# A change to a kernel

A Trainium2 kernel in raw Bass. Each change is traced through the code before it is run; then its result is given, and at the end why.

## The inputs

From the reference program:

~~~python
kernel_name = 'mk_macaron_d1_jaxref_r8_a09fb3'
_drawn_inputs = setup_inputs
def setup_inputs(seed: int=0):
    np.random.seed(seed)
    _w = jnp.asarray
    def _L0_attn_setup():
        import jax, jax.numpy as jnp
        import numpy as np
        HIDDEN = 256
        HEADS = 16
        HEAD_DIM = HIDDEN // HEADS
        NEG = -10000000000.0
        key = jax.random.key(seed)
        k1, k2, k3 = jax.random.split(key, 3)
        x = jax.random.normal(k1, (2, 256, HIDDEN), dtype=jnp.float32)
        w_qkv = jax.random.normal(k2, (HIDDEN, 3 * HIDDEN), dtype=jnp.float32) / np.sqrt(HIDDEN)
        w_out = jax.random.normal(k3, (HIDDEN, HIDDEN), dtype=jnp.float32) / np.sqrt(HIDDEN)
        return {'x': x, 'w_qkv': w_qkv, 'w_out': w_out}
    _L0_attn_in = _L0_attn_setup()
    def _L0_ffn_setup():
        import jax, jax.numpy as jnp
        import numpy as np
        B, S, H, E, I, TOPK = (1, 128, 256, 16, 128, 2)
        SCALE = 1.0
        key = jax.random.key(seed)
        k0, k1, k2, k3 = jax.random.split(key, 4)
        hidden_states = jax.random.normal(k0, (B, S, H), dtype=jnp.float32)
        gate_w = jax.random.normal(k1, (E, H), dtype=jnp.float32) * 0.02
        gate_up_proj = jax.random.normal(k2, (E, H, 2 * I), dtype=jnp.float32) / np.sqrt(H)
        down_proj = jax.random.normal(k3, (E, I, H), dtype=jnp.float32) / np.sqrt(I)
        return {'hidden_states': hidden_states, 'gate_w': gate_w, 'gate_up_proj': gate_up_proj, 'down_proj': down_proj}
    _L0_ffn_in = _L0_ffn_setup()
    _d = {'L0_attn_x': _L0_attn_in['x'], 'L0_attn_w_qkv': _L0_attn_in['w_qkv'], 'L0_attn_w_out': _L0_attn_in['w_out'], 'L0_ffn_gate_w': _L0_ffn_in['gate_w'], 'L0_ffn_gate_up_proj': _L0_ffn_in['gate_up_proj'], 'L0_ffn_down_proj': _L0_ffn_in['down_proj']}
    _x0 = _d['L0_attn_x']
    _d['L0_attn_x'] = jax.random.normal(jax.random.fold_in(jax.random.key(seed), 1), (16, 256, 256), dtype=_x0.dtype)
    del _x0
    return _d
def setup_inputs(seed=0):
    import zlib
    import numpy as np
    out = dict(_drawn_inputs(seed))
    spreads = {}
    factors = {}
    for name, (base, spread) in spreads.items():
        noise = np.random.default_rng([zlib.crc32(name.encode()), seed]).standard_normal(out[name].shape)
        drawn = base * np.exp(spread * noise) if base else spread * noise
        out[name] = jnp.asarray(drawn.astype(out[name].dtype))
    for name, factor in factors.items():
        out[name] = (out[name] * factor).astype(out[name].dtype)
    return out
~~~

## The kernel

This version passes the check below. Parts that the changes do not touch are left out, as marked.

~~~python
import concourse.bass as bass
from concourse import mybir
from contextlib import ExitStack
F32 = mybir.dt.float32
BF16 = mybir.dt.bfloat16
F16 = mybir.dt.float16
U32 = mybir.dt.uint32
I32 = mybir.dt.int32
ALU = mybir.AluOpType
ACT = mybir.ActivationFunctionType
AX = mybir.AxisListType
P = 128
def macaron_block(nc, x_in, w_qkv, w_out, gate_w, gate_up, down, out, stages=("ffn", "attn", "ffn")):
    B, S, H = x_in.shape
    NT = B * S // P
    HC = H // P
    E = gate_w.shape[0]
    I = down.shape[1]
    TOPK = 2
    EW = 32
    NE_T = B * S * TOPK // P + E
    RING = 4
    NK = NE_T // RING
    LOADS = 4
    LATE = 8
    PLACES = 8
    EPS = 1e-5
    HEADS, D = 16, H // 16
    NEG = -1e30
    SLOTS = 7
    VW = 32
    G = HEADS // 4
    NF = stages.count("ffn")
    x_tiles = x_in.rearrange("b (n p) h -> p (b n) h", p=P)
    out_tiles = out.rearrange("b (n p) h -> p (b n) h", p=P)
    normed = nc.dram_tensor("normed", [NT * P, H], F32).ap()
    grouped_out = nc.dram_tensor("grouped_out", [NE_T * P, H], F32).ap()
    ctx = ExitStack()
    with ctx:
        def sb(name, shape, dt=F32):
            return ctx.enter_context(nc.sbuf_tensor(name, shape, dt))
        def sem(name):
            return ctx.enter_context(nc.semaphore(name))
        bank = [ctx.enter_context(nc.psum_tensor(f"bank{i}", [P, 512], F32)) for i in range(8)]
        shared = sb("shared", [P, 4 * HEADS * S // 2])
        taken = [0]
        def lay(n, dims, **sizes):
            taken[0] += n
            assert taken[0] <= 4 * HEADS * S // 2
            return shared[:, taken[0] - n:taken[0]].rearrange(dims, **sizes)
        x_sb = sb("x_sb", [P, NT, H])
        wgu_sb = sb("wgu_sb", [P, E, HC, 2 * I])
# ... lines 53 to 74 left out
        rstd = sb("rstd", [P, NT])
        xnT = shared[:, NT * E:NT * E + 2 * RING * HC * P].rearrange("p (i r c n) -> p i r c n", i=2, r=RING, c=HC)
        logitsT = sb("logitsT", [P, 2, P])
        rows = shared[:, 5 * NT * E:5 * NT * E + 2 * RING * H].rearrange("p (i r h) -> p i r h", i=2, r=RING)
        prob = lay(NT * E, "p (t e) -> p t e", e=E)
        top = [sb(f"top{k}", [P, NT]) for k in range(TOPK)]
        eq = lay(NT * E, "p (t e) -> p t e", e=E)
        cand = lay(NT * E, "p (t e) -> p t e", e=E)
        first = sb("first", [P, NT])
        pick = [lay(NT * E, "p (t e) -> p t e", e=E) for k in range(TOPK)]
        rest = lay(NT * E, "p (t e) -> p t e", e=E)
        picks = sb("picks", [P, NT, E], BF16)
        wsum = sb("wsum", [P, NT])
        wrec = sb("wrec", [P, NT])
        weight = sb("weight", [P, NT, TOPK])
        tot = lay(E * NT, "p (e t) -> p e t", e=E)
        cum = lay(E * NT, "p (e t) -> p e t", e=E)
        more = lay(E * NT, "p (e t) -> p e t", e=E)
        ntile = sb("ntile", [P, E])
        end = sb("end", [P, E])
        begin = sb("begin", [P, E])
        slot_e = more
        slot_t = lay(NT * E, "p (t e) -> p t e", e=E)
        slot_f = sb("slot_f", [P, NT, TOPK])
        slot = sb("slot", [P, NT, TOPK], U32)
        part_u = sb("part_u", [P, NT, TOPK], U32)
        tile_u = sb("tile_u", [P, NT, TOPK], U32)
        part_of = sb("part_of", [P, NT, TOPK])
        tile_of = sb("tile_of", [P, NT, TOPK])
        minus_part = sb("minus_part", [P, NT])
        is_part = lay(PLACES * P // 2, "p (r n) -> p r n", r=PLACES).bitcast(F16)
        is_tile = lay(PLACES * NE_T // 2, "p (r n) -> p r n", r=PLACES).bitcast(F16)
        source = sb("source", [P, NE_T], U32)
        distance = lay(PLACES // TOPK * P // 2, "p (r n) -> p r n", r=PLACES // TOPK).bitcast(F16)
        past = sb("past", [NE_T, E])
        passed = sb("passed", [NE_T, 1])
        place = sb("place", [P, 1])
        eid = sb("eid", [1, NE_T], I32)
        wqk = sb("wqk", [P, HC, 2, 2, P])
        wv = sb("wv", [P, HC, H])
        wout_sb = sb("wout_sb", [P, HC, H])
        ident_b = sb("ident_b", [P, P], BF16)
        future = sb("future", [P, 4, P], BF16)
        an = sb("an", [P, 2, H])
        anT = sb("anT", [P, HC, S])
        BUFS = 3
        ROWS = SLOTS * D
        parts = sb("parts", [P, 2, 3, 2 * S], BF16)
        left = sb("left", [P, 2, 2 * S])
        half = HEADS * S // 2
        spare = sb("spare", [P, 2 * half])
        qT, kT = ([(shared[:, (2 * a + i) * half:(2 * a + i + 1) * half] if i < 2 else spare[:, a * half:(a + 1) * half])
                   .bitcast(BF16).rearrange("p (h n) -> p h n", h=HEADS) for i in range(BUFS)] for a in range(2))
        wqk_in = spare[:, 0:HC * 2 * H].rearrange("p (c f) -> p c f", c=HC)
        v_sb = [sb(f"v_sb{i}", [P, 2, HEADS, VW]) for i in range(2)]
        mx = sb("mx", [P, 2, HEADS])
        nleft = sb("nleft", [P, 2, HEADS])
        nmax = sb("nmax", [P, 2, 3 * HEADS], BF16)
        nmaxT = sb("nmaxT", [3 * HEADS, S], BF16)
        moment = sb("moment", [P, 2, 2, 2])
        pr0 = [sb(f"pr0_{i}", [P, 4, S]) for i in range(2)]
        pr1 = [sb(f"pr1_{i}", [P, 4, P]) for i in range(2)]
        oT = sb("oT", [P, HEADS // 4, S])
        rsum = sb("rsum", [P, 2, HEADS])
        attT = sb("attT", [P, 2, HC, P])
        gathered_rows = sb("gathered_rows", [P, RING, TOPK, H])
        got = [[gathered_rows[:, r, k, :] for k in range(TOPK)] for r in range(RING)]
        xe = lay(RING * H, "p (r h) -> p r h", r=RING)
        xeT = sb("xeT", [P, 2, HC, P])
        att = xeT[:, :, :, :].rearrange("p u c n -> p u (c n)")
        silu = sb("silu", [P, 2, I])
        hid = sb("hid", [P, 2, I])
        hidT = sb("hidT", [P, 2, P])
        ye = shared[:, 0:RING * H].rearrange("p (r h) -> p r h", r=RING)
        mix = sb("mix", [P, 2, H])
        late = shared[:, 0:LATE * TOPK * H].rearrange("p (r k h) -> p r k h", r=LATE, k=TOPK)
        x_loaded = [sem(f"x_loaded{c}") for c in range(LOADS)]
        gw_loaded = sem("gw_loaded")
        wgu_loaded = sem("wgu_loaded")
        wd_loaded = sem("wd_loaded")
        consts = sem("consts")
        const_step = sem("const_step")
        gwT_made = sem("gwT_made")
        gwT_ready = sem("gwT_ready")
        halves_ready = sem("halves_ready")
        step = sem("step")
        stored = sem("stored")
        act_turn = sem("act_turn")
        pool_turn = sem("pool_turn")
        def ffn_sems(f):
            names = ["ln_step", "var_ready", "rstd_ready", "xn_ready", "xn_transposed", "xnT_ready", "logitsT_done",
                     "logitsT_ready", "logits_done", "prob_ready", "picks_ready", "counts_done", "passed_ready",
                     "passed_transposed", "eid_ready", "onehot_ready", "minus_part_ready", "distance_ready",
                     "second_ready", "source_done", "source_ready", "xe_transposed", "xeT_ready",
                     "gu_done", "silu_ready", "hid_ready", "hid_transposed", "hidT_ready", "down_done", "ye_ready"]
            names += ["stats_done"] if f == 0 else []
            names += ["mix_ready", "x_done"] if f == NF - 1 else []
            rings = {"xn_stored": 2, "xe_loaded": RING, "ye_stored": RING, "gathered": LATE if f == NF - 1 else 0}
            found = {n: sem(f"{n}_f{f}") for n in names}
            found.update({n: [sem(f"{n}{r}_f{f}") for r in range(many)] for n, many in rings.items()})
            return found
        at = {n: sem(f"{n}_at") for n in (
            "ones_set", "wqk_ready", "ln_step", "moment_ready", "var_ready", "rstd_ready", "mix_ready", "mixed", "gathered0", "gathered1",
            "gathered2", "gathered3", "an_ready", "an_transposed", "anT_ready", "qk_done", "hi_ready", "left_ready",
            "mid_ready", "low_ready", "stacked_q", "stacked_k", "v_done", "v_ready", "score_done", "max_ready", "nmax_step",
# ... lines 180 to 184 left out
        att_consts = sem("att_consts")
        ffn = [ffn_sems(f) for f in range(NF)]
        count = [0]
        def link(dve, ins):
            count[0] += 1
            ins.then_inc(step, 1)
            dve.wait_ge(step, count[0])
        def later(eng, s, b, per, n):
            if isinstance(b, int) and per * b + n <= 0:
                return
            eng.wait_ge(s, b * per + n)
        def exists(j):
            return not isinstance(j, int) or 0 <= j < NE_T
        block = ctx.enter_context(nc.Block())
        FETCH, MIX, MOMENTS, ROOT, NORM, Q, K, V = "fetch", "mix", "moments", "root", "norm", "q", "k", "v"
        HI_Q, HI_K, LEFT_Q, LEFT_K = "hi q", "hi k", "left q", "left k"
        MID_Q, MID_K, LOW_Q, LOW_K = "mid q", "mid k", "low q", "low k"
        SCORE, MAX, T, MASK, PV, UN, TR, PR = "score", "max", "scoreT", "mask", "pv", "untranspose", "transpose", "project"
        PE_TURN = [(-1, SCORE, 3), (-2, T, 5), (-2, T, 6), (-1, SCORE, 4), (-2, PV, 0), (-1, SCORE, 5), (-2, T, 7),
# ... lines 204 to 208 left out
        ACT_TURN = [(12, MID_Q, 0), (12, HI_K, 0), (10, T, 0), (10, T, 1), (10, T, 2), (10, T, 3), (10, T, 4),
# ... lines 210 to 212 left out
        DVE_TURN = [(17, SCORE, 7), (20, MIX, 0), (17, SCORE, 8), (17, SCORE, 9), (18, LOW_K, 0), (20, MOMENTS, 0),
# ... lines 214 to 216 left out
        POOL_TURN = [(8, FETCH, 2), (3, MASK, 10), (3, MASK, 11), (8, FETCH, 3), (7, ROOT, 0), (9, FETCH, 0),
                     (4, MASK, 1), (4, MASK, 2), (4, MASK, 4), (4, MASK, 5), (9, FETCH, 1), (4, MASK, 7), (4, MASK, 8)]
        SP_TURN = [(0, HI_Q, 0), (0, MID_Q, 0), (0, LOW_Q, 0), (0, HI_K, 0), (0, MID_K, 0), (0, LOW_K, 0), (-1, MAX, 0)]
        def batches(steps, part):
            for i in range(-max(o for o, _, _ in steps), B - min(o for o, _, _ in steps)):
                for o, kind, n in steps:
                    if 0 <= i + o < B:
                        part(kind, n, i + o)
        bankA, bankB, bankC = bank[5], bank[6], bank[7]
        OF = {Q: 0, HI_Q: 0, LEFT_Q: 0, MID_Q: 0, LOW_Q: 0, K: 1, HI_K: 1, LEFT_K: 1, MID_K: 1, LOW_K: 1}
        SLOT_OF = {HI_Q: (0, 3, 4), MID_Q: (1, 5), LOW_Q: (2, 6), HI_K: (0, 5, 6), MID_K: (1, 3), LOW_K: (2, 4)}
        def after(eng, s, n):
            if n > 0:
                eng.wait_ge(s, n)
        def score_of(n):
            return (0, 4 * n, 4) if n < G else (1, 2 * (n - G), 2)
        def scoreT_of(n):
            g, i = n // 3, n % 3
            return (0, 4 * g + 2 * i, 2) if i < 2 else (1, 4 * g, 4)
        def attn_pool(pool):
            def part(kind, n, b):
                if kind == FETCH:
                    t, j = b * 2 + n // TOPK, n % TOPK
                    r = t % RING
                    if j == 0:
                        after(pool, at["mixed"], t - RING + 1)
                    nc.gpsimd.indirect_dma_start(got[r][j], None, grouped_out, bass.IndirectOffsetOnAxis(slot[:, t, j:j + 1], 0))\
                        .then_inc(at[f"gathered{r}"], 16)
                if kind == ROOT:
                    after(pool, at["var_ready"], b + 1)
                    ts = slice(2 * b, 2 * b + 2)
                    nc.gpsimd.tensor_tensor(rstd[:, ts], var[:, ts], minus_half[:, 0:2], ALU.pow).then_inc(at["rstd_ready"], 1)
                if kind == MASK:
                    g, second = n // 3, n % 3 == 2
                    after(pool, at["exp_ready"], 3 * G * b + n + 1)
                    pool.sem_inc(pool_turn, 1)
                    m = (pr1 if second else pr0)[g % 2][:, :, 0:P]
                    nc.gpsimd.affine_select(out=m, in_=m, compare_op=ALU.is_ge, fill=0.0, base=0,
                                            pattern=[[0, 4], [1, P]], channel_multiplier=-1).then_inc(at["masked"], 1)
            batches(POOL_TURN, part)
        def attn_sync(sp):
            def part(kind, n, b):
                if kind == MAX:
                    after(sp, at["nmaxT_ready"], b + 1)
                    after(sp, at["scoreT_done"], 3 * G * (b - BUFS + 1))
                    sp.dma_start(qT[b % BUFS][ROWS:ROWS + 3, :, :], nmaxT[:, :]).then_inc(at["maxed"], 16)
                else:
                    x = OF[kind]
                    ready = {HI_Q: "hi_ready", HI_K: "hi_ready", MID_Q: "mid_ready", MID_K: "mid_ready"}
                    i = {HI_Q: 0, HI_K: 0, MID_Q: 1, MID_K: 1, LOW_Q: 2, LOW_K: 2}[kind]
                    after(sp, at[ready[kind] if kind in ready else "low_ready"], 2 * b + x + 1)
                    after(sp, at["scoreT_done"], 3 * G * (b - BUFS + 1))
                    if b < BUFS:
                        after(sp, at["ones_set"], 1)
                    for slot_no in SLOT_OF[kind]:
                        dst = (qT, kT)[x][b % BUFS][slot_no * D:(slot_no + 1) * D, :, :]
                        sp.dma_start(dst.rearrange("d (h e) n -> d h (e n)", e=2), parts[:, x, i, :])\
                            .then_inc(at[("stacked_q", "stacked_k")[x]], 16)
            batches(SP_TURN, part)
        def attn_tensor(pe):
            pe.wait_ge(at["wqk_ready"], 2 * HC)
            pe.wait_ge(wv_loaded, 16)
            pe.wait_ge(wout_loaded, 16)
            pe.wait_ge(att_consts, 4)
            def part(kind, n, b):
                if kind == NORM:
                    after(pe, at["an_ready"], 2 * b + 2)
                    after(pe, at["left_ready"], 2 * b)
                    for u in range(2):
                        for c in range(HC):
                            last = nc.tensor.transpose(bankA[:, c * S + u * P:c * S + (u + 1) * P],
                                                       an[:, u, c * P:(c + 1) * P], ident[:, :])
                    last.then_inc(at["an_transposed"], 1)
                elif kind in (Q, K):
                    x, dst = OF[kind], (bankB, bankA)[OF[kind]]
                    after(pe, at["anT_ready"], b + 1)
                    if kind == Q:
                        after(pe, at["v_ready"], b)
                    for e in range(2):
                        for c in range(HC):
                            last = nc.tensor.matmul(dst[:, e * S:(e + 1) * S], wqk[:, c, x, e, :], anT[:, c, :],
                                                    start=(c == 0), stop=(c == HC - 1))
                    last.then_inc(at["qk_done"], 1)
                elif kind == V:
                    after(pe, at["left_ready"], 2 * b + 1)
                    for u in range(2):
                        for c in range(HC):
                            last = nc.tensor.matmul(bankB[:, u * H:(u + 1) * H], anT[:, c, u * P:(u + 1) * P], wv[:, c, :],
                                                    start=(c == 0), stop=(c == HC - 1))
                    last.then_inc(at["v_done"], 1)
                elif kind == SCORE:
# ... lines 308 to 313 left out
                    dst, w = bank[3 + n % 2], P * (u + 1)
                    q, k = qT[b % BUFS], kT[b % BUFS]
                    for i in range(nh):
                        nc.tensor.matmul(dst[:, i * w:(i + 1) * w], q[0:ROWS, h0 + i, u * P:(u + 1) * P], k[0:ROWS, h0 + i, 0:w],
                                         start=(i == 0), stop=False, skip_group_check=True)
                    diag = dst[:, :].rearrange("p (h k) -> p h k", k=w)[:, :, u * P:(u + 1) * P]
# ... lines 320 to 327 left out
                elif kind == T:
# ... lines 329 to 333 left out
                    elif n == 2:
                        after(pe, at["attT_ready"], 2 * b)
                    else:
                        after(pe, at["exp_ready"], 3 * G * b + n - 2)
                    dst, w = bank[n % 3], S - kt * P
                    q, k = qT[b % BUFS], kT[b % BUFS]
                    for i in range(nh):
                        h = h0 + i
                        last = nc.tensor.matmul(dst[:, i * w:(i + 1) * w], k[0:ROWS + 3, h, kt * P:(kt + 1) * P],
                                                q[0:ROWS + 3, h, kt * P:S], start=(i == 0), stop=(i == nh - 1),
                                                skip_group_check=True)
                    last.then_inc(at["scoreT_done"], 1)
                elif kind == PV:
# ... lines 347 to 352 left out
                    for kt in range(2):
                        for j in range(4):
                            rhs = pr0[n % 2][:, j, :] if kt == 0 else pr1[n % 2][:, j, :]
                            last = nc.tensor.matmul(bankC[j * VW:(j + 1) * VW, cols + kt * P:cols + S],
                                                    v_sb[b % 2][:, kt, 4 * n + j, :], rhs, start=(kt == 0), stop=(kt == 1),
# ... lines 358 to 378 left out
        def attn_scalar(act):
            act.wait_ge(wqk_loaded, 16)
            for x in range(2):
                for c in range(HC):
                    nc.scalar.activation(wqk[:, c, x, :, :].rearrange("p e (d h) -> p e d h", d=D),
                                         wqk_in[:, c, x * H:(x + 1) * H].rearrange("p (h e d) -> p e d h", e=2, d=D),
                                         ACT.Copy, scale=1.0 if x else 1.0 / float(D) ** 0.5).then_inc(at["wqk_ready"], 1)
            def part(kind, n, b):
                if kind == NORM:
                    after(act, at["an_transposed"], b + 1)
                    after(act, at["v_done"], b)
                    nc.scalar.copy(anT[:, :, :].rearrange("p c n -> p (c n)"), bankA[:, :]).then_inc(at["anT_ready"], 1)
                elif kind in (HI_Q, HI_K):
                    x = OF[kind]
                    after(act, at["qk_done"], 2 * b + x + 1)
                    after(act, at[("stacked_q", "stacked_k")[x]], 16 * SLOTS * b)
                    nc.scalar.copy(parts[:, x, 0, :], (bankB, bankA)[x][:, :]).then_inc(at["hi_ready"], 1)
                elif kind in (MID_Q, MID_K):
                    x = OF[kind]
                    after(act, at["left_ready"], 2 * b + x + 1)
                    nc.scalar.copy(parts[:, x, 1, :], left[:, x, :]).then_inc(at["mid_ready"], 1)
                elif kind == V:
                    after(act, at["v_done"], b + 1)
                    after(act, at["pv_done"], G * (b - 1))
                    nc.scalar.copy(v_sb[b % 2][:, :, :, 0:D], bankB[:, :].rearrange("p (u h d) -> p u h d", u=2, d=D))\
                        .then_inc(at["v_ready"], 1)
                elif kind == PV:
                    after(act, at["pv_done"], G * b + n + 1)
                    nc.scalar.copy(oT[:, n, :], bankC[:, n % 2 * S:(n % 2 + 1) * S]).then_inc(at["oT_ready"], 1)
                elif kind == MAX:
                    after(act, at["nmax_transposed"], b + 1)
                    after(act, at["maxed"], 16 * b)
                    nc.scalar.copy(nmaxT[:, :], bank[3][:, :].bitcast(BF16)[0:3 * HEADS, 0:S]).then_inc(at["nmaxT_ready"], 1)
                elif kind == T:
                    kt, h0, nh = scoreT_of(n)
                    g = n // 3
                    after(act, at["scoreT_done"], 3 * G * b + n + 1)
                    if n % 3 == 0:
                        after(act, at["pv_done"], G * b + g - 1)
                    dst = pr1[g % 2][:, :, :] if kt else pr0[g % 2][:, h0 % 4:h0 % 4 + 2, :]
                    nc.scalar.activation(dst.rearrange("p h n -> p (h n)"), bank[n % 3][:, :], ACT.Exp).then_inc(at["exp_ready"], 1)
                elif kind == TR:
                    after(act, at["att_transposed"], 2 * b + n + 1)
                    nc.scalar.copy(attT[:, n, :, :].rearrange("p c n -> p (c n)"), (bankC, bank[2])[n][:, 0:H]).then_inc(at["attT_ready"], 1)
            batches(ACT_TURN, part)
        def attn_vector(dve):
            for r in range(RING):
                dve.wait_ge(ffn[0]["ye_stored"][r], 16 * NK)
            dve.wait_ge(at["wqk_ready"], 2 * HC)
            for i in range(BUFS):
                last = nc.vector.memset(kT[i][ROWS // 32 * 32:P, :, :], 1.0)
            last.then_inc(at["ones_set"], 1)
            def part(kind, n, b):
                if kind == MIX:
                    for u in range(2):
                        t = b * 2 + u
                        r = t % RING
                        after(dve, at[f"gathered{r}"], 16 * TOPK * (t // RING + 1))
                        nc.vector.scalar_tensor_tensor(out=mix[:, u, :], in0=got[r][0], scalar=weight[:, t, 0:1],
                                                       in1=x_sb[:, t, :], op0=ALU.mult, op1=ALU.add).then_inc(at["mix_ready"], 1)
                    for u in range(2):
                        t = b * 2 + u
                        after(dve, at["mix_ready"], t + 1)
                        nc.vector.scalar_tensor_tensor(out=x_sb[:, t, :], in0=got[t % RING][1], scalar=weight[:, t, 1:2],
                                                       in1=mix[:, u, :], op0=ALU.mult, op1=ALU.add).then_inc(at["mixed"], 1)
                elif kind == MOMENTS:
                    for u in range(2):
                        after(dve, at["mixed"], 2 * b + u + 1)
                        row_stats(b * 2 + u).then_inc(at["ln_step"], 1)
                    for u in range(2):
                        after(dve, at["ln_step"], 2 * b + u + 1)
                        nc.vector.bn_aggr(moment[:, b % 2, u, :], stats[:, b * 2 + u, :]).then_inc(at["moment_ready"], 1)
                    after(dve, at["moment_ready"], 2 * b + 2)
                    nc.vector.tensor_scalar(var[:, 2 * b:2 * b + 2], moment[:, b % 2, :, 1], EPS, None, ALU.add)\
                        .then_inc(at["var_ready"], 1)
                elif kind == NORM:
                    after(dve, at["rstd_ready"], b + 1)
                    after(dve, at["an_transposed"], b)
                    for u in range(2):
                        t = b * 2 + u
                        nc.vector.tensor_scalar(an[:, u, :], x_sb[:, t, :], moment[:, b % 2, u, 0:1], rstd[:, t:t + 1],
                                                ALU.subtract, ALU.mult).then_inc(at["an_ready"], 1)
                elif kind in (LEFT_Q, LEFT_K):
                    x = OF[kind]
                    after(dve, at["hi_ready"], 2 * b + x + 1)
                    nc.vector.tensor_tensor(left[:, x, :], (bankB, bankA)[x][:, :], parts[:, x, 0, :], ALU.subtract)\
# ... lines 465 to 500 left out
            batches(DVE_TURN, part)
        def ffn_sync(sp, f):
            s = ffn[f]
            def store_normed(i, k):
                sp.wait_ge(s["xn_ready"], (k * 2 + i + 1) * RING)
                sp.dma_start(normed.rearrange("(n p) h -> p n h", p=P)[:, bass.ds((k * 2 + i) * RING, RING), :],
                             rows[:, i, :, :]).then_inc(s["xn_stored"][i], 16)
            def store(r, k):
                sp.wait_ge(s["ye_ready"], k * RING + r + 1)
                sp.dma_start(grouped_out[bass.ds((k * RING + r) * P, P), :], ye[:, r, :]).then_inc(s["ye_stored"][r], 16)
            with sp.Fori(0, NT // RING // 2) as k:
                for i in range(2):
                    store_normed(i, k)
            if f == 0:
                for g in range(0, E, 4):
                    if g == 4:
                        sp.dma_start(wqk_in, w_qkv.rearrange("(c p) f -> p c f", p=P)[:, :, 0:2 * H]).then_inc(wqk_loaded, 16)
                        sp.dma_start(wv[:, :, :], w_qkv.rearrange("(c p) f -> p c f", p=P)[:, :, 2 * H:3 * H]).then_inc(wv_loaded, 16)
                        sp.dma_start(wout_sb[:, :, :], w_out.rearrange("(c p) f -> p c f", p=P)).then_inc(wout_loaded, 16)
                    for c in range(HC):
                        sp.dma_start(wgu_sb[:, g:g + 4, c, :],
                                     gate_up[g:g + 4, c * P:(c + 1) * P, :].rearrange("e p f -> p e f")).then_inc(wgu_loaded, 16)
                    sp.dma_start(wd_sb[:, g:g + 4, :], down[g:g + 4].rearrange("e i h -> i e h")).then_inc(wd_loaded, 16)
            with sp.Fori(0, NK) as k:
                for r in range(RING):
                    store(r, k)
        @block.sync
        def _(sp):
            step_ = NT // LOADS
            for c in range(LOADS):
                sp.dma_start(x_sb[:, c * step_:(c + 1) * step_, :], x_tiles[:, c * step_:(c + 1) * step_, :]).then_inc(x_loaded[c], 16)
            for n, st in enumerate(stages):
                if st == "ffn":
                    ffn_sync(sp, stages[:n].count("ffn"))
                else:
                    attn_sync(sp)
            s = ffn[NF - 1]
            with sp.Fori(0, NT // 2) as k:
                sp.wait_ge(s["x_done"], k * 2 + 2)
                sp.dma_start(out_tiles[:, bass.ds(k * 2, 2), :], x_sb[:, bass.ds(k * 2, 2), :]).then_inc(stored, 16)
            sp.wait_ge(stored, 16 * (NT // 2))
        def ffn_pool(pool, f):
            s = ffn[f]
            def inverse_root(c):
                pool.wait_ge(s["var_ready"], c + 1)
                w = NT // LOADS
                nc.gpsimd.tensor_tensor(rstd[:, c * w:(c + 1) * w], var[:, c * w:(c + 1) * w], minus_half[:, :], ALU.pow)\
                    .then_inc(s["rstd_ready"], 1)
            for c in range(LOADS):
                inverse_root(c)
            def fetch(j):
                r = j % RING
                if j >= RING:
                    pool.wait_ge(s["xe_transposed"], j - RING + 1)
                nc.gpsimd.indirect_dma_start(xe[:, r, :], None, normed,
                                             bass.IndirectOffsetOnAxis(source[:, j:j + 1], 0)).then_inc(s["xe_loaded"][r], 16)
            pool.wait_ge(s["xn_transposed"], NT)
            for q in range(2):
                pool.wait_ge(s["xn_stored"][q], 16 * (NT // RING // 2))
            pool.wait_ge(s["source_ready"], 1)
            for j in range(NE_T):
                fetch(j)
            for r in range(RING):
                pool.wait_ge(s["ye_stored"][r], 16 * NK)
            if f < NF - 1:
                return
            for t in range(NT):
                if t >= LATE:
                    pool.wait_ge(s["x_done"], t - LATE + 1)
                for j in range(TOPK):
                    nc.gpsimd.indirect_dma_start(late[:, t % LATE, j, :], None, grouped_out,
                                                 bass.IndirectOffsetOnAxis(slot[:, t, j:j + 1], 0)).then_inc(s["gathered"][t % LATE], 16)
        @block.gpsimd
        def _(pool):
            nc.gpsimd.memset(ident[:, :], 0.0).then_inc(const_step, 1)
            nc.gpsimd.memset(tri[:, :], 1.0).then_inc(const_step, 1)
            nc.gpsimd.memset(seg[:, :, :], 1.0).then_inc(const_step, 1)
            pool.wait_ge(const_step, 3)
            nc.gpsimd.affine_select(out=ident[:, :], in_=ident[:, :], compare_op=ALU.not_equal, fill=1.0,
                                    base=0, pattern=[[-1, P]], channel_multiplier=1).then_inc(consts, 1)
            nc.gpsimd.affine_select(out=tri[:, :], in_=tri[:, :], compare_op=ALU.is_gt, fill=0.0,
                                    base=0, pattern=[[1, P]], channel_multiplier=-1).then_inc(consts, 1)
            nc.gpsimd.memset(seg[:, :, 0:1], 0.0).then_inc(consts, 1)
            nc.gpsimd.memset(ones[:, :], 1.0).then_inc(consts, 1)
            nc.gpsimd.memset(one_e[:, :], 1.0).then_inc(consts, 1)
            nc.gpsimd.iota(rev[:, :], [[-1, E]], base=E, channel_multiplier=0,
                           allow_small_or_imprecise_dtypes=True).then_inc(consts, 1)
            nc.gpsimd.iota(thr[:, :], [[P, NT]], base=0, channel_multiplier=0,
                           allow_small_or_imprecise_dtypes=True).then_inc(consts, 1)
            nc.gpsimd.iota(tile_no[:, :], [[1, NE_T]], base=0, channel_multiplier=0,
                           allow_small_or_imprecise_dtypes=True).then_inc(consts, 1)
            nc.gpsimd.iota(lane[:, :], [[1, P]], base=0, channel_multiplier=0,
                           allow_small_or_imprecise_dtypes=True).then_inc(consts, 1)
            nc.gpsimd.iota(token[:, :], [[P, NT]], base=-NT * P // 2, channel_multiplier=1,
                           allow_small_or_imprecise_dtypes=True).then_inc(consts, 1)
            nc.gpsimd.memset(minus_half[:, :], -0.5).then_inc(consts, 1)
            nc.gpsimd.iota(place[:, :], [[1, 1]], base=0, channel_multiplier=1,
                           allow_small_or_imprecise_dtypes=True).then_inc(consts, 1)
            pool.wait_ge(consts, 12)
            nc.gpsimd.memset(ident_b[:, :], 0.0).then_inc(const_step, 1)
            nc.gpsimd.memset(future[:, :, :], 0.0).then_inc(const_step, 1)
            for i in range(2):
                nc.gpsimd.memset(v_sb[i][:, :, :, :], 0.0).then_inc(const_step, 1)
            pool.wait_ge(const_step, 7)
            nc.gpsimd.affine_select(out=ident_b[:, :], in_=ident_b[:, :], compare_op=ALU.not_equal, fill=1.0,
                                    base=0, pattern=[[-1, P]], channel_multiplier=1).then_inc(att_consts, 1)
            nc.gpsimd.affine_select(out=future[:, :, :], in_=future[:, :, :], compare_op=ALU.is_ge, fill=NEG,
                                    base=0, pattern=[[0, 4], [-1, P]], channel_multiplier=1).then_inc(att_consts, 1)
            for i in range(2):
                nc.gpsimd.memset(v_sb[i][:, :, :, D:D + 1], 1.0).then_inc(att_consts, 1)
            for n, st in enumerate(stages):
                if st == "ffn":
                    ffn_pool(pool, stages[:n].count("ffn"))
                else:
                    attn_pool(pool)
        def ffn_tensor(pe, f):
            s = ffn[f]
            def route_transposes(i, k):
                for r in range(RING):
                    pe.wait_ge(s["xn_ready"], k * RING + r + 1)
                    later(pe, s["xnT_ready"], k, RING, r - RING + 1)
                    for c in range(HC):
                        last = nc.tensor.transpose(bank[r][:, c * P:(c + 1) * P], rows[:, i, r, c * P:(c + 1) * P], ident[:, :])
                    last.then_inc(s["xn_transposed"], 1)
            def route_logits(i, k):
                pe.wait_ge(s["xnT_ready"], (k + 1) * RING)
                later(pe, s["logitsT_ready"], k, 1, 0)
                for c in range(HC):
                    for r in range(RING):
                        last = nc.tensor.matmul(bank[4][r * EW:(r + 1) * EW, 0:P], gwT[:, c, :], xnT[:, i, r, c, :],
                                                start=(c == 0), stop=(c == HC - 1), skip_group_check=True)
                last.then_inc(s["logitsT_done"], 1)
            ROUNDS = NT // RING
            for k in range(ROUNDS + 1):
# ... lines 635 to 639 left out
                if k > 1 or k == ROUNDS:
                    for q in ([k - 2] if k < ROUNDS else [k - 2, k - 1]):
                        pe.wait_ge(s["logitsT_ready"], q + 1)
                        nc.tensor.transpose(bank[5 + q // 4][:, q % 4 * P:(q % 4 + 1) * P], logitsT[:, q % 2, :], ident[:, :])\
# ... lines 644 to 650 left out
            def place_tokens(k, r, first, last):
                pe.wait_ge(s["onehot_ready"], k * PLACES + r + 1)
                if r % TOPK:
                    pe.wait_ge(s["second_ready"], k * (PLACES // TOPK) + r // TOPK + 1)
                nc.tensor.matmul(bank[5][:, 0:NE_T], is_part[:, r, :], is_tile[:, r, :], start=first, stop=last,
                                 skip_group_check=True).then_inc(s["source_done"], 1)
# ... lines 657 to 664 left out
            def transpose_in(r, k, loaded):
                u = r % 2
                j = k * RING + r
                pe.wait_ge(s["xe_loaded"][r], 16 * loaded)
                for c in range(HC):
                    last = nc.tensor.transpose(bank[u][:, c * P:(c + 1) * P], xe[:, r, c * P:(c + 1) * P], ident[:, :])
                last.then_inc(s["xe_transposed"], 1)
            def gate_up_mm(r, j, e):
                u = r % 2
                pe.wait_ge(s["xeT_ready"], j + 1)
                for c in range(HC):
                    last = nc.tensor.matmul(bank[2 + u][:, 0:2 * I], xeT[:, u, c, :], wgu_sb[:, e, c, :],
                                            start=(c == 0), stop=(c == HC - 1))
                last.then_inc(s["gu_done"], 1)
            def transpose_hid(u, j):
                pe.wait_ge(s["hid_ready"], j + 1)
                nc.tensor.transpose(bank[4 + u][:, 0:P], hid[:, u, :], ident[:, :]).then_inc(s["hid_transposed"], 1)
            def down_mm(u, j, e):
                pe.wait_ge(s["hidT_ready"], j + 1)
                later(pe, s["ye_ready"], j, 1, -1)
                nc.tensor.matmul(bank[6 + u][:, 0:H], hidT[:, u, :], wd_sb[:, e, :], start=True, stop=True).then_inc(s["down_done"], 1)
# ... lines 686 to 690 left out
            def read_expert(j, r):
                pe.reg_load(expert[r], eid[0:1, bass.ds(j, 1)])
            def expert_of(r):
                return pe.snap(expert[r % RING], min_val=0, max_val=E - 1)
# ... lines 695 to 709 left out
            steps(0, range(RING))
            with pe.Fori(1, NK - 1) as k:
                steps(k, range(RING))
            steps(NK - 1, range(RING + 2))
        @block.tensor
        def _(pe):
            pe.wait_ge(consts, 12)
            pe.wait_ge(gw_loaded, 16)
            for c in range(HC):
                last = nc.tensor.transpose(bank[7][:, c * E:(c + 1) * E], gw_sb[:, c * P:(c + 1) * P], ident[0:E, 0:E])
            last.then_inc(gwT_made, 1)
            pe.wait_ge(gwT_ready, 1)
            for n, st in enumerate(stages):
                if st == "ffn":
                    ffn_tensor(pe, stages[:n].count("ffn"))
                else:
                    attn_tensor(pe)
        def ffn_scalar(act, f):
            s = ffn[f]
            def route_copies(k, i):
                for r in range(RING):
                    act.wait_ge(s["xn_transposed"], k * RING + r + 1)
                    later(act, s["logitsT_done"], k, 1, -1)
                    nc.scalar.copy(xnT[:, i, r, :, :].rearrange("p c n -> p (c n)"), bank[r][:, 0:H]).then_inc(s["xnT_ready"], 1)
            def logits_copy(k, i):
                act.wait_ge(s["logitsT_done"], k + 1)
                later(act, s["logits_done"], k, 1, -1)
                nc.scalar.copy(logitsT[:, i, :], bank[4][:, 0:P]).then_inc(s["logitsT_ready"], 1)
# ... lines 738 to 748 left out
            def evac_in(u, j):
                act.wait_ge(s["xe_transposed"], j + 1)
                nc.scalar.copy(xeT[:, u, :, :].rearrange("p c n -> p (c n)"), bank[u][:, 0:H]).then_inc(s["xeT_ready"], 1)
            def silu_gate(u, j):
                act.wait_ge(s["gu_done"], j + 1)
                nc.scalar.activation(silu[:, u, :], bank[2 + u][:, 0:I], ACT.Silu).then_inc(s["silu_ready"], 1)
            def second_parts(k):
                n = PLACES // TOPK
                later(act, s["second_ready"], k, n, 0)
                act.sem_inc(act_turn, 1)
                for q in range(n):
                    nc.scalar.activation(distance[:, q, :], lane_h[:, :], ACT.Abs, bias=minus_part[:, bass.ds(k * n + q, 1)])\
                        .then_inc(s["distance_ready"], 1)
                for q in range(n):
                    act.wait_ge(s["distance_ready"], k * n + q + 1)
                    later(act, s["source_done"], k, PLACES, q * TOPK + 2 - PLACES)
                    nc.scalar.activation(is_part[:, q * TOPK + 1, :], distance[:, q, :], ACT.Relu, scale=-1.0, bias=one_e[:, 0:1])\
                        .then_inc(s["second_ready"], 1)
# ... lines 767 to 771 left out
            evac_in(0, 0)
            with act.Fori(0, NK - 1) as k:
                for r in range(RING):
                    evac_in((r + 1) % 2, k * RING + r + 1)
                    silu_gate(r % 2, k * RING + r)
            for r in range(RING):
                if r < RING - 1:
                    evac_in((r + 1) % 2, (NK - 1) * RING + r + 1)
                silu_gate(r % 2, (NK - 1) * RING + r)
        @block.scalar
        def _(act):
            act.dma_start(gw_sb[:, :], gate_w).then_inc(gw_loaded, 16)
            for n, st in enumerate(stages):
                if st == "ffn":
                    ffn_scalar(act, stages[:n].count("ffn"))
                else:
                    attn_scalar(act)
        def row_stats(t):
            return nc.vector.bn_stats(stats[:, t, :], x_sb[:, t, :])
# ... lines 791 to 803 left out
        def normalise(dst, t):
            return nc.vector.tensor_scalar(dst, x_sb[:, t, :], mean[:, bass.ds(t, 1)], rstd[:, bass.ds(t, 1)],
                                           ALU.subtract, ALU.mult)
        def flat(a):
            return a[:, :, :].rearrange("p a b -> p (a b)")
        def over_e(v):
            return v[:, :].unsqueeze(2).broadcast_to([P, NT, E])
        def ffn_vector(dve, f):
            s = ffn[f]
            per = NT // LOADS
            def moments(c):
                if f == 0:
                    dve.wait_ge(x_loaded[c], 16)
                    with dve.Fori(c * per // RING, (c + 1) * per // RING) as q:
                        for r in range(RING):
                            row_stats(q * RING + r).then_inc(s["stats_done"], 1)
                    dve.wait_ge(s["stats_done"], (c + 1) * per)
                layernorm_moments(dve, s, slice(c * per, (c + 1) * per), c)
            def normalised(k):
                later(dve, s["xn_transposed"], k, RING, -RING)
                later(dve, s["xn_stored"][k % 2], k // 2, 16, 0)
                for r in range(RING):
                    normalise(rows[:, k % 2, r, :], k * RING + r).then_inc(s["xn_ready"], 1)
# ... lines 827 to 862 left out
            link(dve, nc.vector.tensor_tensor(begin[:, :], end[:, :], ntile[:, :], ALU.subtract))
            nc.vector.tensor_reduce(passed[:, :], past[:, :], AX.X, ALU.add).then_inc(s["passed_ready"], 1)
            link(dve, nc.vector.tensor_tensor(slot_e[:, :, :], cum[:, :, :], tot[:, :, :], ALU.subtract))
            link(dve, nc.vector.tensor_scalar(begin[:, :], begin[:, :], float(P), None, ALU.mult))
            link(dve, nc.vector.tensor_tensor(slot_e[:, :, :], slot_e[:, :, :],
                                              begin[:, :].unsqueeze(2).broadcast_to([P, E, NT]), ALU.add))
            link(dve, nc.vector.tensor_tensor(slot_t[:, :, :], bank[3][:, :].rearrange("p (t e) -> p t e", e=E),
                                              slot_e[:, :, :].rearrange("p e t -> p t e"), ALU.add))
            for j in range(TOPK):
                link(dve, nc.vector.tensor_tensor(cand[:, :, :], slot_t[:, :, :], pick[j][:, :, :], ALU.mult))
                link(dve, nc.vector.tensor_reduce(slot_f[:, :, j], cand[:, :, :], AX.X, ALU.add))
            link(dve, nc.vector.tensor_copy(slot[:, :, :], slot_f[:, :, :]))
            nc.vector.tensor_scalar(part_u[:, :, :], slot[:, :, :], P - 1, None, ALU.bitwise_and)
            link(dve, nc.vector.tensor_scalar(tile_u[:, :, :], slot[:, :, :], P.bit_length() - 1, None, ALU.logical_shift_right))
            nc.vector.tensor_copy(part_of[:, :, :], part_u[:, :, :])
            link(dve, nc.vector.tensor_copy(tile_of[:, :, :], tile_u[:, :, :]))
            dve.wait_ge(halves_ready, 2)
            def one_hots(k):
                for r in range(PLACES):
                    t, j = k * (PLACES // TOPK) + r // TOPK, r % TOPK
                    later(dve, s["source_done"], k, PLACES, r - PLACES + 1)
                    if j == 0:
                        nc.vector.tensor_scalar(is_part[:, r, :], lane_h[:, :], part_of[:, t, j:j + 1], None, ALU.is_equal)
                    nc.vector.tensor_scalar(is_tile[:, r, :], tile_h[:, :], tile_of[:, t, j:j + 1], token[:, bass.ds(t, 1)],
                                            ALU.is_equal, ALU.mult).then_inc(s["onehot_ready"], 1)
            nc.vector.tensor_scalar(minus_part[:, :], part_of[:, :, 1], -1.0, None, ALU.mult).then_inc(s["minus_part_ready"], 1)
            one_hots(0)
            dve.wait_ge(s["passed_transposed"], 1)
            nc.vector.tensor_scalar(eid[:, :], bank[6][0:1, 0:NE_T], float(E - 1), None, ALU.min).then_inc(s["eid_ready"], 1)
            with dve.Fori(1, NT * TOPK // PLACES) as k:
                one_hots(k)
            dve.wait_ge(s["source_done"], NT * TOPK)
            nc.vector.tensor_scalar(source[:, :], bank[5][:, 0:NE_T], float(NT * P // 2), None, ALU.add)\
                .then_inc(s["source_ready"], 1)
            def gated(u, j):
                dve.wait_ge(s["silu_ready"], j + 1)
                nc.vector.tensor_tensor(hid[:, u, :], bank[2 + u][:, I:2 * I], silu[:, u, :], ALU.mult).then_inc(s["hid_ready"], 1)
            def evac_hid(u, j):
                dve.wait_ge(s["hid_transposed"], j + 1)
                nc.vector.tensor_copy(hidT[:, u, :], bank[4 + u][:, 0:P]).then_inc(s["hidT_ready"], 1)
            def evac_out(r, j, k):
                dve.wait_ge(s["down_done"], j + 1)
                later(dve, s["ye_stored"][r], k, 16, 0)
                nc.vector.tensor_copy(ye[:, r, :], bank[6 + r % 2][:, 0:H]).then_inc(s["ye_ready"], 1)
            def expert_round(k, rs):
                for r in rs:
                    j = k * RING + r
                    if exists(j - 1):
                        evac_hid((r - 1) % 2, j - 1)
                    if exists(j):
                        gated(r % 2, j)
                    if exists(j - 2):
                        evac_out((r - 2) % RING, j - 2, k - 1 if r < 2 else k)
            expert_round(0, range(RING))
            expert_round(1, range(RING))
            with dve.Fori(2, NK - 1) as k:
                expert_round(k, range(RING))
            expert_round(NK - 1, range(RING + 2))
            if f < NF - 1:
                return
            def combine(r, t, k):
                dve.wait_ge(s["gathered"][r], (k + 1) * (16 * TOPK))
                nc.vector.scalar_tensor_tensor(out=mix[:, t % 2, :], in0=late[:, r, 0, :], scalar=weight[:, t, 0:1],
                                               in1=x_sb[:, t, :], op0=ALU.mult, op1=ALU.add).then_inc(s["mix_ready"], 1)
                dve.wait_ge(s["mix_ready"], t + 1)
                nc.vector.scalar_tensor_tensor(out=x_sb[:, t, :], in0=late[:, r, 1, :], scalar=weight[:, t, 1:2],
                                               in1=mix[:, t % 2, :], op0=ALU.mult, op1=ALU.add).then_inc(s["x_done"], 1)
            for t in range(NT):
                combine(t % LATE, t, t // LATE)
        @block.vector
        def _(dve):
# ... lines 934 to 940 left out
            for n, st in enumerate(stages):
                if st == "ffn":
                    ffn_vector(dve, stages[:n].count("ffn"))
                else:
                    attn_vector(dve)
_INS = ["L0_attn_x", "L0_attn_w_qkv", "L0_attn_w_out", "L0_ffn_gate_w", "L0_ffn_gate_up_proj", "L0_ffn_down_proj"]
def kernel(**inputs):
# ... lines 948 to 952 left out
    for name in _INS:
        a = _np.ascontiguousarray(inputs[name])
        arrays[f"in_{name}_dram"] = a
        args.append(nc.dram_tensor(f"in_{name}_dram", a.shape, mybir.dt.from_np(a.dtype), kind="ExternalInput").ap())
    shape = arrays["in_L0_attn_x_dram"].shape
    args.append(nc.dram_tensor("out_0_dram", shape, F32, kind="ExternalOutput").ap())
# ... lines 959 to 962 left out
~~~

## The check

Each version is built for the chip and then run in the instruction-level simulator with its race detector on. The run must end, and the outputs must be finite and agree with the reference within bounds. A version can fail by a data race, a semaphore race, a deadlock, NaN or inf, wrong values, a read of memory that it has not written, or a refusal by the build. The simulator fills memory that was never written with NaN and refuses most reads of bytes that still belong to an earlier tile.

## Change 1, to the kernel above

~~~diff
--- before.py
+++ after.py
@@ -139,7 +139,7 @@
         attT = sb("attT", [P, 2, HC, P])
         gathered_rows = sb("gathered_rows", [P, RING, TOPK, H])
         got = [[gathered_rows[:, r, k, :] for k in range(TOPK)] for r in range(RING)]
-        xe = lay(RING * H, "p (r h) -> p r h", r=RING)
+        xe = shared[:, RING * H:2 * RING * H].rearrange("p (r h) -> p r h", r=RING)
         xeT = sb("xeT", [P, 2, HC, P])
         att = xeT[:, :, :, :].rearrange("p u c n -> p u (c n)")
         silu = sb("silu", [P, 2, I])
@@ -267,7 +267,7 @@
                     after(sp, at[ready[kind] if kind in ready else "low_ready"], 2 * b + x + 1)
                     after(sp, at["scoreT_done"], 3 * G * (b - BUFS + 1))
                     if b < BUFS:
-                        after(sp, at["ones_set"], 1)
+                        after(sp, at["ones_set"], 4 * BUFS)
                     for slot_no in SLOT_OF[kind]:
                         dst = (qT, kT)[x][b % BUFS][slot_no * D:(slot_no + 1) * D, :, :]
                         sp.dma_start(dst.rearrange("d (h e) n -> d h (e n)", e=2), parts[:, x, i, :])\
@@ -422,12 +422,6 @@
                     nc.scalar.copy(attT[:, n, :, :].rearrange("p c n -> p (c n)"), (bankC, bank[2])[n][:, 0:H]).then_inc(at["attT_ready"], 1)
             batches(ACT_TURN, part)
         def attn_vector(dve):
-            for r in range(RING):
-                dve.wait_ge(ffn[0]["ye_stored"][r], 16 * NK)
-            dve.wait_ge(at["wqk_ready"], 2 * HC)
-            for i in range(BUFS):
-                last = nc.vector.memset(kT[i][ROWS // 32 * 32:P, :, :], 1.0)
-            last.then_inc(at["ones_set"], 1)
             def part(kind, n, b):
                 if kind == MIX:
                     for u in range(2):
@@ -560,6 +554,9 @@
             pool.wait_ge(s["source_ready"], 1)
             for j in range(NE_T):
                 fetch(j)
+                n = j // 2 - 4
+                if f == 0 and j % 2 == 0 and 0 <= n < 4 * BUFS:
+                    nc.gpsimd.memset(kT[n // 4][ROWS // 32 * 32:P, n % 4 * 4:n % 4 * 4 + 4, :], 1.0).then_inc(at["ones_set"], 1)
             for r in range(RING):
                 pool.wait_ge(s["ye_stored"][r], 16 * NK)
             if f < NF - 1:
~~~

### Trace

**1. The diff.**
- Hunk 1: `xe` moves from `lay(RING * H, ...)` to `shared[:, 1024:2048]` (fp32 columns).
- Hunk 2: SP's wait on `at["ones_set"]` for b < 3 goes from 1 to 12.
- Hunk 3: removes from `attn_vector` the waits on `ffn[0]["ye_stored"][r]` ≥ 16·NK and `wqk_ready` ≥ 4, three DVE memsets of `kT[i][96:128]`, and the `ones_set` increment.
- Hunk 4: adds GpSimd memsets of `kT[n//4][96:128, 4 heads, :]` in `ffn_pool` for f = 0, each incrementing `ones_set`.

**2. Constants.** B=16, S=H=256, NT=32, E=16, NE_T=64+16=80, NK=20, D=16, ROWS=112, `ROWS // 32 * 32` = 96, half=2048. `shared` has 8192 fp32 columns, `spare` 4096.

**3. Where kT lies.** With a=1: i=0 gives `shared[:, 4096:6144]`, i=1 gives `shared[:, 6144:8192]`, i=2 gives `spare[:, 2048:4096]`. One head is 256 bf16 = 128 fp32 columns, so each memset covers 512 fp32 columns on partitions 96..127.

**4. The lay map.** In order, 512 columns each: `prob` 0–512, `eq` –1024, `cand` –1536, `pick[0]` –2048, `pick[1]` –2560, `rest` –3072, `tot` –3584, `cum` –4096, `more` –4608, `slot_t` –5120. Then `is_part` (512) –5632, `is_tile` (320) –5952, `distance` (256) –6208. The old `xe` was 6208–7232, inside kT[1]. Lines 53–74 are left out; any `lay` there would shift the map. Aliases: `xnT` 512–2560, `rows` 2560–4608, `ye` 0–1024, `late` 0–4096.

**5. Does the new `xe` collide with live routing data?** It covers `cand`, `pick[0]` and part of `xnT`. The first write is `fetch(0)`, behind `pool.wait_ge(s["source_ready"], 1)`.
- `cand` and `pick` are accessed last by `link`ed DVE instructions in the `slot_f` loop, each waited to completion before `source` is written.
- `xnT` is read by `route_logits`, whose completion reaches `logitsT_done`, then ACT's `logits_copy`, then the logits transposes. These feed the routing ahead of `slot`, partly through left-out lines. PE's `place_tokens` matmuls come later in `ffn_tensor`, and the Trainium skill, "PSUM — Partial Sum Buffer", states that matmuls complete in program order, so `source_done` ≥ 64 also follows those reads.
- ACT's writes of `xnT` precede those reads through `xnT_ready`.

`ye` ends at column 1024 and is disjoint.

**6. `xe` against later users.** For f=0, qT[0] is `shared[:, 0:2048]`. SP's first stacking DMA waits on `hi_ready` ≥ 1, which follows `qk_done`. That comes from PE matmuls later than every `transpose_in`, each of which waited on `xe_loaded`.

For f=1, `late[:, r]` spans r·512 onward, so r=2,3 now overlap `xe`. The late fetches follow `pool.wait_ge(s["ye_stored"][r], 320)` for all r. Store 79 needs `ye_ready` 80, which needs `down_done` 80, which follows the last transpose of `xe` through `xeT_ready`. The `ye_stored` waits close this overlap.

For f=1, `xe` now also lies over qT[0], last read by the scoreT matmuls of batch 15. `source_ready` of f=1 follows later PE work, so that pair is ordered too.

**7. The memsets by hand.** n = j//2 − 4 with j even: j=8 gives n=0 (kT[0], 4096–4608); j=16 gives n=4 (kT[1], 6144–6656); j=24 gives n=8 (`spare` 2048–2560); j=30 gives n=11 (`spare` 3584–4096). That makes 12 increments, matching `4 * BUFS`. Heads 0..15 of all three buffers are covered. The target is SBUF, bf16, start partition 96, 32 partitions: legal for GpSimd. The regions are disjoint from each other, and the neighbouring Pool instructions are DMAs into columns 1024–2048 that read `source`.

**8. kT[0] and kT[1] against their FFN aliases.** Columns 4096–8192 hold part of `rows`, plus `more`, `slot_t`, `is_part`, `is_tile` and `distance`.
- `rows`: SP's stores are covered by `xn_stored[q]` ≥ 64, and PE's reads by `xn_transposed` ≥ 32. Pool waits on both before the loop.
- `more` and `slot_t`: linked DVE instructions before `source_ready`.
- `is_part` and `is_tile`: read by the 64 `place_tokens` matmuls, and `source_ready` follows `dve.wait_ge(s["source_done"], NT * TOPK)`. The writers precede those matmuls through `onehot_ready` and `second_ready`.
- `distance`: each Relu read increments `second_ready`, which odd r waits on up to 32.

Nothing in the expert phase touches 4096–8192 once `xe` has moved. With the old `xe`, n=4..6 would have overwritten it; hunk 1 removes that collision.

**9. kT[2] against `wqk_in`, after the removed `wqk_ready` wait.** Is the weight staging overwritten? `wqk_in = spare[:, 0:HC * 2 * H]` is columns 0–1024, inside qT[2] (0–2048). kT[2] starts at 2048, so the memsets miss it.

qT[2] is first written at b=2 after `hi_ready`. ACT's four `wqk` copies complete before PE passes `pe.wait_ge(at["wqk_ready"], 2 * HC)`, which precedes `qk_done`. That PE wait remains.

**10. What else did the removed `ye_stored` waits guard?** Is the qT[0] write over `ye` (0–1024) still ordered after SP's `ye` stores? Issue order on SP's queue does not show it. The chain is: Pool waits on `ye_stored` ≥ 320 at the end of `ffn_pool`, then runs FETCH, which increments `gathered{r}`. DVE MIX waits on that, followed by `mixed`, MOMENTS, ROOT on Pool, `an_ready`, `an_transposed`, `anT_ready`, `qk_done`, `hi_ready`, and the SP DMA. Every link is a semaphore wait. DVE's first attention instruction, MIX, writes `mix` and `x_sb` and reads `got` and `weight`, none of them in `shared`. Parts of `attn_vector` are left out.

**11. Consumers of the ones.** The T matmuls read `k[0:ROWS + 3]`, where rows 112–114 come from the memsets. SP's slot 6 DMA writes rows 96–111 over the memset, after `ones_set` ≥ 12. Only the full count of all twelve increments meets that wait, so there is no ambiguity. PE's waits for SCORE and T are left out. SCORE needs the stacked data, and those DMAs are issued behind the 12. Later batches rewrite rows 0–111 only. FFN f=1 reuses the columns after attention and does no memset.

**12. Deadlock?** The memsets wait on nothing, and they finish inside FFN 0. The Trainium skill, "SBUF — State Buffer", describes the shared DVE/GpSimd port as a lock held for one instruction, which delays but does not cycle. `fetch(j)` still depends only on `xe_transposed` ≥ j−3.

**13. Weighing.** No printed pair of accesses is left unordered, the count of 12 matches, space does not grow, and every byte read from kT is written first. The riskiest new access is the memset over `more`, `slot_t`, `is_part`, `is_tile` and `rows` in kT[0], closed by `pool.wait_ge(s["source_ready"], 1)` together with the `xn_stored` and `xn_transposed` waits. Next is the qT[0] DMA over `ye`, now ordered only through Pool's `ye_stored` waits and the long chain of step 10. The remaining risk is a data race in left-out lines. The forecast is a pass.

Verdict before the run: it passes the check (chance of passing: 82 in 100).

### Result

The version failed with a data race.

~~~text
RaceCondition: Serialization hazard (Pool instruction with Q7 core 0 writing SBUF partitions 96-111 then Pool instruction with Q7 core 6 writing SBUF partitions 96-111): the earlier instruction is Pool instruction #75 and engine Pool is only synchronized with Pool instructions through #32 when the current instruction issues; two Q7 cores both reading, or both writing, the same 16 SBUF partitions at the same time can corrupt data and hang the Pool engine (seen on trn2 hardware). Make the Pool engine wait for the earlier instruction's completion before it issues the current one.
Earlier instruction:
I-893 :  PL Memset out=[dt.bfloat16@spare_set+793600:[[8192, 32], [1, 1024]]] mode=Const constant=16256  update:S[ones_set_at]++1
Current instruction:
I-1119 :  PL TensorTensor wait:S[var_ready_at]>=1 out=[dt.float32@rstd_set:[[32, 128], [1, 2]]] in=[dt.float32@var_set:[[32, 128], [1, 2]], dt.float32@minus_half_set:[[8, 128], [1, 2]]] op=AluOpType.pow  update:S[rstd_ready_at]++1
~~~

## Trying a fix

The earlier instruction is a bf16 memset of `spare`: offset 793600 = 96·8192 + 7168, and 7168 bf16 is fp32 column 3584, so n=11, issued at j=30. Q7 cores count from the operand's start partition, 96, so core 0 writes partitions 96-111. The current one is ROOT's `rstd` pow over 128 partitions, where core 6 writes 96-111. Its wait, `var_ready` ≥ 1, covers no memset; nor do the `ye_stored` waits, since no expert work needs `ones_set`. Only SP waits on that count. Hunk 4, moving the memsets from DVE to Pool, set it off. Pool must see all twelve complete before its next compute instruction. Waiting behind the fetch loop covers ROOT, MASK and FFN 1 at once. Earlier full-height Pool writes are closed through `rstd_ready` and `xn_transposed`; successive memsets share one core mapping.

~~~diff
--- before.py
+++ after.py
@@ -558,4 +558,6 @@
                 if f == 0 and j % 2 == 0 and 0 <= n < 4 * BUFS:
                     nc.gpsimd.memset(kT[n // 4][ROWS // 32 * 32:P, n % 4 * 4:n % 4 * 4 + 4, :], 1.0).then_inc(at["ones_set"], 1)
+            if f == 0:
+                pool.wait_ge(at["ones_set"], 4 * BUFS)
             for r in range(RING):
                 pool.wait_ge(s["ye_stored"][r], 16 * NK)
~~~

The Pool queue itself now waits for `ones_set` ≥ 12, the full count of its own memsets, before ROOT, MASK or any later Pool compute instruction. The memsets stand ahead of the wait and wait on nothing after `source_ready`, so no cycle forms; the count is 12 and no space is added. What remains is a second fault hidden by the first, most likely over the moved `xe` or in left-out attention lines. A pass is expected. Chance of passing: 90 in 100.

The patched version passed the check.

The pass confirms that ordering ROOT behind all twelve memsets removes the reported hazard; the patched version was not run on a chip. It cures the fault and keeps every hunk. It gives up the freedom of attention's FETCH DMAs to issue before the count; a wait at the first ROOT would have kept it for the FETCHes issued ahead of that ROOT.

"wait on nothing after `source_ready`" is false: `fetch` puts `xe_transposed` waits ahead. Closure through `rstd_ready` rests on left-out lines.

## Why change 1 failed

Two Pool compute instructions in which different Q7 cores both write, or both read, the same 16 partitions need a completion wait or an explicit drain between them, even when their bytes are disjoint. The rule is the checker's, and the Trainium skill, "GPSIMD Engine Reference", agrees that program order is no barrier between cores. Before the change VectorE wrote the ones, and the printed Pool compute operands start at partition 0. On a chip, whether the two cores meet depends on timing.

The trace in hindsight. Step 7 stopped short: "start partition 96, 32 partitions: legal for GpSimd" and "the neighbouring Pool instructions are DMAs" are true, since the build took the memsets and fetches surround them. But the step went no further than the DMAs, and treated disjoint regions as enough. Step 10 passed "ROOT on Pool" only as a link in another chain.

The printed code shows the first Pool compute operand that starts off partition 0, and `ones_set` waited on by SP alone. Step 12's "they finish inside FFN 0" has no wait behind it. Its "The memsets wait on nothing" is false too: on Pool's queue they stand behind the `xe_transposed` waits of `fetch`. Step 13's "No printed pair of accesses is left unordered" is false for memset and ROOT.

The columns and the count of 12 in step 7 hold, and the patched version keeps both.

To carry over. When a change gives GpSimd a compute instruction whose operand has another start partition than its neighbours', count the Q7 cores from each start. Find the GpSimd compute instructions before and after it in which a different core writes, or reads, the same 16 partitions as it does. Check that a completion wait that covers the earlier of each pair, or an explicit drain behind it, comes before the later, even when the two touch different tensors.
